# A change to a kernel

A Trainium2 kernel in raw Bass. Each change is traced through the code before it is run; then its result is given, and at the end why.

## The inputs

From the reference program:

~~~python
kernel_name = 'mk_macaron_d2_jaxref_r8_c2bab6'
~~~

The reference program's inputs, by name, type and shape:

~~~text
L0_attn_x: float32 [4, 1024, 128]
L0_attn_qkv_w: float32 [384, 128]
L0_attn_qkv_b: float32 [384]
L0_attn_proj_w: float32 [128, 128]
L0_attn_proj_b: float32 [128]
L0_ffn_W_r: float32 [128, 128]
L0_ffn_W_k: float32 [128, 128]
L0_ffn_W_v: float32 [128, 128]
L0_ffn_mu_r: float32 [128]
L0_ffn_mu_k: float32 [128]
L1_attn_Wq: float32 [128, 128]
L1_attn_bq: float32 [128]
L1_attn_Wk: float32 [128, 128]
L1_attn_bk: float32 [128]
L1_attn_Wv: float32 [128, 128]
L1_attn_bv: float32 [128]
L1_attn_Wo: float32 [128, 128]
L1_attn_bo: float32 [128]
L1_ffn_norm_scale: float32 [128]
L1_ffn_w_router: float32 [8, 128]
L1_ffn_w_up: float32 [8, 512, 128]
L1_ffn_w_down: float32 [8, 128, 256]
~~~

## The kernel

This version passes the check below. Parts that the changes do not touch are left out, as marked.

~~~python
from contextlib import ExitStack
from itertools import chain
import numpy as np
import concourse.bass as bass
from concourse import mybir
F32 = mybir.dt.float32
BF16 = mybir.dt.bfloat16
I32 = mybir.dt.int32
U32 = mybir.dt.uint32
ALU = mybir.AluOpType
ACT_FN = mybir.ActivationFunctionType
AX_X = mybir.AxisListType.X
P = 128
BATCH, SEQ, DIM = 4, 1024, 128
TOKENS = BATCH * SEQ
TILES = TOKENS // P
TPB = SEQ // P
BANK = 512
TPG = BANK // P
GROUPS = TILES // TPG
HEADS, HD = 16, 8
EXPERTS, TOPK, HIDDEN = 8, 2, 256
LN_EPS, RMS_EPS = 1e-5, 1e-6
SLOT_TILES = TOKENS * TOPK // P + EXPERTS - 1
SLOTS = SLOT_TILES * P
EXPERT_COLS = 2 * HIDDEN + HIDDEN // P * DIM
Q_PARTS = (0, 0, 1, 1, 0, 2)
K_PARTS = (0, 1, 0, 1, 2, 0)
QK_ROWS = len(Q_PARTS) * HD
MAX_ROWS = 2
MAX_SCORE = 60.0
STACK = 64
PAIRS = HEADS // 2
HEADS_PER_GROUP = 4
class Step:
    def __init__(self, issue):
        self.issue, self.raises = issue, []
    def then_inc(self, sem, by):
        self.raises.append((sem, by))
class Queue:
    def __init__(self):
        self.steps, self.registers = [], {}
    def put(self, issue):
        self.steps.append(Step(issue))
        return self.steps[-1]
    def issue_all(self, engine):
        for step in self.steps:
            instruction = step.issue(engine)
            for sem, by in step.raises:
                instruction.then_inc(sem, by)
    def only_if(self, flag, body):
        def issue(engine):
            with engine.If(engine.value_load(flag, min_val=0, max_val=1) != 0):
                body.issue_all(engine)
        self.put(issue)
    def wait_ge(self, *a):
        return self.put(lambda e: e.wait_ge(*a))
    def dma_start(self, *a, **k):
        return self.put(lambda e: e.dma_start(*a, **k))
    def indirect_dma_start(self, *a, **k):
        return self.put(lambda e: e.indirect_dma_start(*a, **k))
    def matmul(self, *a, **k):
        return self.put(lambda e: e.matmul(*a, **k))
    def load_offset(self, key, offset):
        def issue(e):
            self.registers[key] = e.value_load(offset, min_val=0, max_val=(EXPERTS - 1) * EXPERT_COLS)
        self.put(issue)
    def matmul_by_expert(self, out, stationary, moving, width, key, start=True, stop=True):
        return self.put(lambda e: e.matmul(out, stationary, moving[:, bass.ds(self.registers[key], width)],
                                           start=start, stop=stop))
    def transpose(self, *a, **k):
        return self.put(lambda e: e.transpose(*a, **k))
    def activation(self, *a, **k):
        return self.put(lambda e: e.activation(*a, **k))
    def memset(self, *a, **k):
        return self.put(lambda e: e.memset(*a, **k))
    def tensor_copy(self, *a, **k):
        return self.put(lambda e: e.tensor_copy(*a, **k))
    def tensor_scalar(self, *a, **k):
        return self.put(lambda e: e.tensor_scalar(*a, **k))
    def tensor_tensor(self, *a, **k):
        return self.put(lambda e: e.tensor_tensor(*a, **k))
    def scalar_tensor_tensor(self, *a, **k):
        return self.put(lambda e: e.scalar_tensor_tensor(*a, **k))
    def tensor_tensor_scan(self, *a, **k):
        return self.put(lambda e: e.tensor_tensor_scan(*a, **k))
    def tensor_reduce(self, *a, **k):
        return self.put(lambda e: e.tensor_reduce(*a, **k))
    def reciprocal(self, *a, **k):
        return self.put(lambda e: e.reciprocal(*a, **k))
    def bn_stats(self, *a, **k):
        return self.put(lambda e: e.bn_stats(*a, **k))
    def bn_aggr(self, *a, **k):
        return self.put(lambda e: e.bn_aggr(*a, **k))
class Program:
    def __init__(self, nc):
        self.sbuf_tensor, self.psum_tensor = nc.sbuf_tensor, nc.psum_tensor
        self.semaphore, self.dram_tensor = nc.semaphore, nc.dram_tensor
        self.tensor, self.vector, self.scalar, self.gpsimd, self.sync = (Queue() for _ in range(5))
    def build(self, nc):
        with nc.Block() as block:
            block.tensor(self.tensor.issue_all)
            block.vector(self.vector.issue_all)
            block.scalar(self.scalar.issue_all)
            block.gpsimd(self.gpsimd.issue_all)
            block.sync(self.sync.issue_all)
class Signal:
    def __init__(self, nc, ctx, name):
        self.sem, self.count, self.name = ctx.enter_context(nc.semaphore(name)), 0, name
    def after(self, instruction, by=1):
        instruction.then_inc(self.sem, by)
        self.count += by
        return (self, self.count)
def wait(engine, *marks):
    for mark in marks:
        if mark is not None:
            engine.wait_ge(mark[0].sem, mark[1])
class Ring:
    def __init__(self, banks):
        self.banks, self.free, self.n = list(banks), [None] * len(banks), -1
    def take(self):
        self.n = (self.n + 1) % len(self.banks)
        return self.n, self.banks[self.n], self.free[self.n]
    def narrow(self, engine, other, banks):
        wait(engine, *self.free)
        wait(other, *self.free)
        self.banks, self.free, self.n = list(banks), [None] * len(banks), -1
class Stage:
    def __init__(self, core, name):
        self.core, self.nc, self.name, self.ctx = core, core.nc, name, ExitStack()
        ctx = core.ctx
        self.pe = Signal(self.nc, ctx, f"{name}_pe")
        self.dve = Signal(self.nc, ctx, f"{name}_dve")
        self.act = Signal(self.nc, ctx, f"{name}_act")
        self.pool = Signal(self.nc, ctx, f"{name}_pool")
        self.dmas = []
    def sbuf(self, name, shape, dtype=F32):
        return self.ctx.enter_context(self.nc.sbuf_tensor(f"{self.name}_{name}", shape, dtype))
    def dma_signal(self, name):
        s = Signal(self.nc, self.core.ctx, f"{self.name}_{name}")
        self.dmas.append(s)
        return s
    def close(self):
        for engine in self.core.engines:
            for s in (self.pe, self.dve, self.act, self.pool, *self.dmas):
                if s.count:
                    wait(engine, (s, s.count))
        self.ctx.close()
PRODUCT, LONG_PRODUCT, OTHER = "uses the tensor engine", "fills the time of two such pieces", "uses others only"
class Side:
    def __init__(self):
        self.work = []
        self.rest = 0
    def add(self, work, first=False):
        one = [work, next(work)]
        self.work.insert(0 if first else len(self.work), one)
        return one
    def piece(self, one):
        try:
            one[1] = next(one[0])
        except StopIteration:
            self.work.remove(one)
    def run(self):
        products = 0
        for one in self.work[:2]:
            kind = one[1]
            if kind != OTHER:
                products += 1
                if self.rest or products > 1:
                    continue
            self.piece(one)
            if kind == LONG_PRODUCT:
                self.rest = 2
        self.rest = max(0, self.rest - 1)
    def finish(self, one):
        while one in self.work:
            self.piece(one)
    def finish_all(self):
        while self.work:
            self.finish(self.work[0])
class Core:
    def __init__(self, nc, ctx):
        self.nc, self.ctx = nc, ctx
        self.engines = (nc.tensor, nc.vector, nc.scalar, nc.gpsimd, nc.sync)
    def sbuf(self, name, shape, dtype=F32):
        return self.ctx.enter_context(self.nc.sbuf_tensor(name, shape, dtype))
def take_statistics(core, st, group, ready):
    wait(core.nc.vector, ready)
    for t in range(group * TPG, (group + 1) * TPG):
        m = st.dve.after(core.nc.vector.bn_stats(out=core.stats[:, t, :], in_=core.x[:, t, :]))
    wait(core.nc.vector, m)
    for t in range(group * TPG, (group + 1) * TPG):
        st.dve.after(core.nc.vector.bn_aggr(out=core.moments[:, t, :], in_=core.stats[:, t, :]))
def norm_factors(core, st, with_rms=False):
    nc = core.nc
    V = nc.vector
    var, std, fix = (st.sbuf(f"ln_{k}", [P, TILES]) for k in ("var", "std", "fix"))
    st.rstd = st.sbuf("rstd", [P, TILES])
    def chained(instruction):
        m = st.dve.after(instruction)
        wait(V, m)
        return m
    def inverse_root(m, out):
        wait(nc.scalar, m)
        m = st.act.after(nc.scalar.activation(std[:, :], var[:, :], ACT_FN.Sqrt))
        wait(V, m)
        chained(V.reciprocal(out, std[:, :]))
        chained(V.tensor_tensor(fix[:, :], var[:, :], out, ALU.mult))
        chained(V.tensor_tensor(fix[:, :], fix[:, :], out, ALU.mult))
        chained(V.tensor_scalar(fix[:, :], fix[:, :], -0.5, 1.5, ALU.mult, ALU.add))
        return chained(V.tensor_tensor(out, out, fix[:, :], ALU.mult))
# ... lines 212 to 214 left out
        st.scale_rms = st.sbuf("rms_scale", [P, TILES])
# ... lines 216 to 220 left out
def normalised(core, st, group, out, factors_ready, free=None):
    V = core.nc.vector
    wait(V, factors_ready, free)
    for i in range(TPG):
        t = group * TPG + i
        m = st.dve.after(V.tensor_scalar(out[:, i, :], core.x[:, t, :], core.moments[:, t, 0:1], st.rstd[:, t:t + 1],
                                         ALU.subtract, ALU.mult))
    return m
def to_channels(core, st, ring, source, ready, out, engine):
    nc = core.nc
    slot, bank, free = ring.take()
    wait(nc.tensor, free, ready)
    for i in range(TPG):
        m = nc.tensor.transpose(core.ps[:, bank, i * P:(i + 1) * P], source[:, i, :], core.ident[:, :])
# ... lines 235 to 242 left out
def channel_mix(core, name, w, mu_r, mu_k):
    nc = core.nc
    T, V, A, G = nc.tensor, nc.vector, nc.scalar, nc.gpsimd
    st = Stage(core, name)
    ring = Ring(range(8))
    m_factors = norm_factors(core, st)
    xt = st.sbuf("xt", [P, BATCH, 1 + SEQ])
    m_zero = st.pool.after(G.memset(xt[:, :, 0:1], 0.0))
    rest = st.sbuf("rest", [P, 2])
# ... lines 252 to 259 left out
    NB = 2
# ... lines 261 to 265 left out
        slot, bank, free = ring.take()
# ... lines 267 to 279 left out
    def normalise(g):
        if g < GROUPS:
            m_xn[g] = normalised(core, st, g, xn[:, g % NB, :, :], m_factors, m_xn_read.get(g - NB))
    def turn(g):
        if g < GROUPS:
            b, at = g // 2, (g % 2) * BANK
            m_xn_read[g], m_xt[g] = to_channels(core, st, ring, xn[:, g % NB, :, :], m_xn[g],
                                                xt[:, b, 1 + at:1 + at + BANK], "act")
# ... lines 288 to 290 left out
    for g in range(GROUPS):
        b, at = g // 2, (g % 2) * BANK
        turn(g + 1)
        slot, bank, free = ring.take()
# ... lines 295 to 301 left out
        slot, bank, free = ring.take()
        wait(T, free)
        for i in range(TPG):
            o = core.ps[:, bank, i * P:(i + 1) * P]
            T.matmul(o, xt[:, b, 1 + at + i * P:1 + at + (i + 1) * P], mixed[:, 0, :], start=True, stop=False)
            m = T.matmul(o, xt[:, b, at + i * P:at + (i + 1) * P], mixed[:, 1, :], start=False, stop=True)
        m = st.pe.after(m)
        wait(A, m, m_value_free.get(g - NB))
# ... lines 310 to 319 left out
def project_group(core, st, ring, heads_out, ready, group, weights, bias_rows, scratch, scratch_free):
    nc = core.nc
    T, V = nc.tensor, nc.vector
    slot, bank, free = ring.take()
# ... lines 324 to 328 left out
    m = ring.free[slot] = st.dve.after(V.tensor_copy(scratch, core.ps[:, bank, :]))
    yield PRODUCT
    slot, bank, free = ring.take()
    wait(T, free, m)
    for i in range(TPG):
        m = T.matmul(core.ps[:, bank, i * P:(i + 1) * P], scratch[:, i * P:(i + 1) * P], weights, start=True, stop=True)
    m_scratch = m = st.pe.after(m)
    xg = core.x[:, group * TPG:(group + 1) * TPG, :]
# ... lines 337 to 340 left out
    m_added = st.pool.after(nc.gpsimd.tensor_tensor(xg, xg, bias_rows[:, None, :].broadcast_to([P, TPG, DIM]), ALU.add))
    return m_read, m_scratch, m_added
def load_stacks(core, signal, parts, qk, stack):
    for s in range(2):
        for row, part in enumerate(K_PARTS if qk else Q_PARTS):
            src = parts[qk, part].rearrange("(r s d) t -> s d r t", s=2, d=HD)[s]
            rows = slice(s * STACK + row * HD, s * STACK + (row + 1) * HD)
            m = signal.after(core.nc.sync.dma_start(stack[rows, s, :, :] if qk else stack[rows, :, :], src), 16)
    return m
def softmax_attention(core, w, dram):
    nc = core.nc
    T, V, A, G, S = nc.tensor, nc.vector, nc.scalar, nc.gpsimd, nc.sync
    st = Stage(core, "attn")
    VW = HD + 1
    HALVES = SEQ // BANK
    LAG, NP = 2, 3
    HEAD_GROUPS = HEADS // HEADS_PER_GROUP
    SCORE_BANKS, PV_BANK, AUX_BANKS = ((0, 1), (2, 3), (4, 5)), 6, (7,)
    qs = st.sbuf("q_stack", [P, 2, PAIRS, SEQ], BF16)
    ks = st.sbuf("k_stack", [P, 2, 2, PAIRS, SEQ], BF16)
    v = st.sbuf("v", [P, 2, TPB, HEADS, VW])
    probs = st.sbuf("probs", [P, NP, HEADS_PER_GROUP * BANK])
    xn = st.sbuf("xn", [P, TPG, DIM])
    xt = st.sbuf("xt", [P, SEQ])
    t_cos, t_sin = (st.sbuf(k, [P, BANK]) for k in ("t_cos", "t_sin"))
    roped, square = (st.sbuf(k, [P, 2, BANK]) for k in ("roped", "square"))
    parts = st.sbuf("parts", [P, 2, 3, BANK], BF16)
    k_norms = st.sbuf("k_norms", [P, HALVES])
    k_top, k_of = st.sbuf("k_top", [P, 1]), st.sbuf("k_of", [P, HEADS])
    q_norm = st.sbuf("q_norm", [P, TPB, HEADS])
    upper, lower, width, neg_max = (st.sbuf(k, [P, HEADS, TPB]) for k in ("upper", "lower", "width", "neg_max"))
    lowest = st.sbuf("lowest", [P, 1])
    wide = st.sbuf("wide", [P, BATCH], I32)
    half_max = st.sbuf("half_max", [P, HEADS, TPB, HALVES])
    max_parts = st.sbuf("max_parts", [P, 2, P], BF16)
# ... lines 376 to 383 left out
    m_factors = norm_factors(core, st)
    wait(V, core.m_rope)
    def blank_stacks(buffer):
        ones = float(np.frombuffer(np.array([0x3F80, 0x3F80], np.uint16).tobytes(), np.float32)[0])
        def fill(rows, stacks, value):
            m = st.pool.after(G.memset(stacks[rows].rearrange("p r t -> p (r t)").bitcast(F32), value))
            wait(G, m)
            return m
        fill(slice(0, P), qs[:, buffer, :, :], 0.0)
        for s in range(2):
            fill(slice((1 - s) * STACK, (2 - s) * STACK), ks[:, buffer, s, :, :], 0.0)
            m = fill(slice(s * STACK + 32, (s + 1) * STACK), ks[:, buffer, s, :, :], ones)
        return m
    m_blank = {0: blank_stacks(0)}
    ring = Ring(range(8))
    own_head = core.own_block[:, :].rearrange("p (h c) -> p h c", c=HD + 1)[:, :, 0]
    m_stack_free, m_v_free = [None, None], [None, None]
    m_stack, m_v, m_max, m_xt = {}, {}, {}, {}
    m_xn_read, m_xt_read, m_squared, m_parts_stored = {}, None, [None, None], [None, None]
    m_norms = None
    def rows_in(b):
        for half in range(HALVES):
            g = HALVES * b + half
            m = normalised(core, st, g, xn[:, :, :], m_factors, m_xn_read.get(g - 1))
            yield PRODUCT
            wait(V, m_xt_read)
            m_xn_read[g], m_xt[b, half] = to_channels(core, st, ring, xn[:, :, :], m,
                                                      xt[:, half * BANK:(half + 1) * BANK], "dve")
    def project(b):
        turns = [(qk, half) for qk in range(2) for half in range(HALVES)]
        m_rotated, m_square = {}, {}
        def rotate(i):
            nonlocal m_xt_read
            qk, half = turns[i]
            cols = slice(half * BANK, (half + 1) * BANK)
            for which in range(2):
                yield LONG_PRODUCT
                slot, bank, free = ring.take()
                wait(T, free, m_xt[b, half])
                m = m_xt_read = st.pe.after(T.matmul(core.ps[:, bank, :], w["qk"][:, 2 * qk + which, :], xt[:, cols],
                                                     start=True, stop=True))
                wait(V, m, m_rotated.get(i - 1))
                table, dst = ((core.cos, t_cos), (core.sin, t_sin))[which]
                m = ring.free[slot] = st.dve.after(V.scalar_tensor_tensor(
                    dst[:, :], core.ps[:, bank, :], w["qk_bias"][:, 2 * qk + which:2 * qk + which + 1],
                    table[:, cols], ALU.add, ALU.mult))
            wait(G, m)
            m_rotated[i] = st.pool.after(G.tensor_tensor(roped[:, i % 2, :], t_cos[:, :], t_sin[:, :], ALU.add))
        def split(i):
            qk, half = turns[i]
            cols = slice(half * BANK, (half + 1) * BANK)
            k = i % 2
            wait(V, m_rotated[i], m_squared[k])
            m = m_square[i] = st.dve.after(V.tensor_tensor(square[:, k, :], roped[:, k, :], roped[:, k, :], ALU.mult))
            wait(V, m, m_parts_stored[k])
            for part in range(3):
                m = st.dve.after(V.tensor_copy(parts[:, k, part, :], roped[:, k, :]))
                wait(V, m)
                if part < 2:
                    m = st.dve.after(V.tensor_tensor(roped[:, k, :], roped[:, k, :], parts[:, k, part, :], ALU.subtract))
                    wait(V, m)
            wait(S, m, m_stack.get(b - 2))
            m_parts_stored[k] = parts_dma[k].after(
                S.dma_start(dram["parts"][b % 2, qk, :, :, cols].rearrange("k p t -> p k t"), parts[:, k, :, :]), 16)
        def norms(i):
            nonlocal m_norms
            qk, half = turns[i]
            k = i % 2
            slot, bank, free = ring.take()
            wait(T, free, m_square[i])
            if qk:
                m = m_squared[k] = st.pe.after(T.matmul(core.ps[:, bank, :], core.same_head[:, :], square[:, k, :],
                                                        start=True, stop=True))
                wait(V, m, m_norms)
                m_norms = ring.free[slot] = st.dve.after(V.tensor_reduce(k_norms[:, half:half + 1],
                                                                        core.ps[:, bank, :], AX_X, ALU.max))
                return
            for j in range(TPG):
                m = T.matmul(core.ps[:, bank, j * HEADS:(j + 1) * HEADS], square[:, k, j * P:(j + 1) * P], own_head,
                             start=True, stop=True)
            m = m_squared[k] = st.pe.after(m)
            wait(V, m)
            m_norms = ring.free[slot] = st.dve.after(V.tensor_copy(
                q_norm[:, half * TPG:(half + 1) * TPG, :].rearrange("p t h -> p (t h)"),
                core.ps[:, bank, 0:TPG * HEADS]))
        yield from rotate(0)
        for i in range(len(turns)):
            if i + 1 < len(turns):
                yield from rotate(i + 1)
            yield OTHER
            split(i)
            yield LONG_PRODUCT if turns[i][0] else PRODUCT
            norms(i)
            if i % HALVES == HALVES - 1:
                fill_stacks(b, turns[i][0])
    def values(b):
        nonlocal m_xt_read
        wait(V, m_v_one)
        for half in range(HALVES):
            yield LONG_PRODUCT
            slot, bank, free = ring.take()
            wait(T, free, m_xt[b, half])
            for i in range(TPG):
                at = half * BANK + i * P
                m = T.matmul(core.ps[:, bank, i * P:(i + 1) * P], xt[:, at:at + P], w["v"], start=True, stop=True)
            m_xt_read = m = st.pe.after(m)
            wait(V, m, m_v_free[b % 2])
            m_v[b] = ring.free[slot] = st.dve.after(V.tensor_tensor(
                v[:, b % 2, half * TPG:(half + 1) * TPG, :, 0:HD],
                core.ps[:, bank, :].rearrange("p (t h d) -> p t h d", t=TPG, h=HEADS),
                w["v_bias"].rearrange("p (h d) -> p h d", h=HEADS)[:, None, :, :].broadcast_to([P, TPG, HEADS, HD]),
                ALU.add))
    def fill_stacks(b, qk):
        wait(S, *m_parts_stored, m_stack_free[b % 2], m_blank[b % 2])
        m_stack[b] = load_stacks(core, stack_dma[b % 2], dram["parts"][b % 2], qk,
                                 (ks[:, b % 2, :, :, :] if qk else qs[:, b % 2, :, :]))
    def true_maxima(b):
        pe, dve = Signal(nc, core.ctx, f"max_pe{b}"), Signal(nc, core.ctx, f"max_dve{b}")
        products, reductions = Queue(), Queue()
        turns = [(pair, qt, s, half) for pair in range(PAIRS) for qt in range(TPB) for s in range(2)
                 for half in range(HALVES)]
        m_reduced = {}
        for i, (pair, qt, s, half) in enumerate(turns):
            rows = slice(s * STACK, s * STACK + QK_ROWS)
            bank = AUX_BANKS[i % len(AUX_BANKS)]
            wait(products, m_reduced.get(i - len(AUX_BANKS)))
            m = pe.after(products.matmul(core.ps[:, bank, :], qs[rows, b % 2, pair, qt * P:(qt + 1) * P],
                                         ks[rows, b % 2, s, pair, half * BANK:(half + 1) * BANK], start=True, stop=True))
            wait(reductions, m)
            m_reduced[i] = dve.after(reductions.tensor_reduce(half_max[:, 2 * pair + s, qt, half:half + 1],
                                                              core.ps[:, bank, :], AX_X, ALU.max))
        wait(reductions, m_reduced[len(turns) - 1])
        m = dve.after(reductions.tensor_reduce(
            neg_max[:, :, :].rearrange("p h q -> p (h q)"), half_max[:, :, :, :].rearrange("p h q k -> p (h q) k"),
            AX_X, ALU.max, negate=True))
        wait(products, m)
        return products, reductions
    def chained(instruction):
        m = st.dve.after(instruction)
        wait(V, m)
        return m
    def shifts(b):
        SAMPLE = BANK // (HEADS_PER_GROUP * TPB)
        yield PRODUCT
        wait(V, m_norms)
        chained(V.tensor_reduce(k_top[:, :], k_norms[:, :], AX_X, ALU.max))
        m = chained(V.tensor_scalar(k_of[:, :], own_head, k_top[:, 0:1], 1.0 / HD, ALU.mult, ALU.mult))
        slot, bank, free = ring.take()
        wait(T, free, m)
        m = st.pe.after(T.matmul(core.ps[:, bank, 0:HEADS], core.ones_f[:, :], k_of[:, :], start=True, stop=True))
        wait(V, m)
        ring.free[slot] = chained(V.tensor_tensor(
# ... lines 536 to 538 left out
        for s, first in ((s, first) for s in range(2) for first in range(0, PAIRS, HEADS_PER_GROUP)):
            yield PRODUCT
            slot, bank, free = ring.take()
            wait(T, free, m_stack[b])
# ... lines 543 to 561 left out
        slot, bank, free = ring.take()
# ... lines 563 to 567 left out
        products, reductions = true_maxima(b)
# ... lines 569 to 571 left out
        slot, bank, free = ring.take()
        m = st.pe.after(T.transpose(core.ps[:, bank, 0:P], neg_max[:, :, :].rearrange("p h q -> p (h q)"),
                                    core.ident[:, :]))
        wait(V, m, (max_store, max_store.count) if max_store.count else None)
        chained(V.tensor_copy(max_parts[:, 0, :], core.ps[:, bank, 0:P]))
        m = ring.free[slot] = st.dve.after(V.tensor_tensor(max_parts[:, 1, :], core.ps[:, bank, 0:P],
# ... lines 578 to 581 left out
        for s in range(2):
            first = s * STACK + QK_ROWS
            src = dram["maxima"][b].rearrange("k (r s j) q -> s k r (j q)", s=2, j=TPB)[s]
            m_max[b] = max_load.after(S.dma_start(qs[first:first + MAX_ROWS, b % 2, :, :], src), 16)
    def prepare(b, pause):
        yield from rows_in(b)
        yield from project(b)
        yield from values(b)
        for _ in range(pause):
            yield OTHER
        yield from shifts(b)
# ... lines 593 to 596 left out
    def scores_and_exp(n, b, group, half, kt):
        if kt == group == half == 0:
            wait(T, m_max[b])
        for e in range(2):
            k = (2 * n + e) % len(SCORE_BANKS)
            pair = 2 * group + e
            wait(T, slot_free[k])
            for s in range(2):
                m = T.matmul(core.ps[:, SCORE_BANKS[k][s], :], ks[:, b % 2, s, pair, kt * P:(kt + 1) * P],
                             qs[:, b % 2, pair, half * BANK:(half + 1) * BANK], start=True, stop=True)
            m = m_stack_free[b % 2] = st.pe.after(m)
            wait(A, m, m_pv.get(n - NP) if e == 0 else None)
            slot_free[k] = st.act.after(A.activation(
                probs[:, n % NP, 2 * e * BANK:2 * (e + 1) * BANK],
                core.ps[:, SCORE_BANKS[k][0]:SCORE_BANKS[k][1] + 1, :].rearrange("p a n -> p (a n)"), ACT_FN.Exp,
                scale=HD ** -0.5))
        m_exp[n] = slot_free[k]
    def weighted_sums(n, b, group, half, kt):
        wait(T, m_exp[n], *((m_v[b], pv_free[0]) if kt == 0 else ()))
        for j in range(HEADS_PER_GROUP):
            m = T.matmul(core.ps[32 * j:32 * j + VW, PV_BANK, :], v[:, b % 2, kt, HEADS_PER_GROUP * group + j, :],
                         probs[:, n % NP, j * BANK:(j + 1) * BANK], start=kt == 0, stop=kt == TPB - 1)
        m_pv[n] = m_v_free[b % 2] = st.pe.after(m)
        if kt == TPB - 1:
            side.add(divide(m_pv[n], b, group, half), first=True)
    def divide(m, b, group, half):
        k = (HALVES * group + half) % 2
        wait(V, m, m_sums_read[k])
        m = pv_free[0] = st.dve.after(V.tensor_copy(sums[:, k, :], core.ps[:, PV_BANK, :]))
        yield PRODUCT
        slot, bank, free = ring.take()
        wait(T, m, free)
# ... lines 629 to 633 left out
        m = st.dve.after(V.reciprocal(inv[:, k, :, :], got[:, :, :, HD]))
        wait(V, m, m_heads_read[half] if group == 0 else None)
        out = heads_out[:, half, :, group * 32:(group + 1) * 32].rearrange("p t (j d) -> p t j d", d=HD)
        m = ring.free[slot] = st.dve.after(V.tensor_tensor(
            out, got[:, :, :, 0:HD], inv[:, k, :, :, None].broadcast_to([P, TPG, HEADS_PER_GROUP, HD]), ALU.mult))
        if group == HEAD_GROUPS - 1:
            yield PRODUCT
            g = HALVES * b + half
            m_heads_read[half], m_scratch[0], m = yield from project_group(
                core, st, ring, heads_out[:, half, :, :], m, g, w["proj"], w["proj_bias"], scratch[:, :], m_scratch[0])
            yield OTHER
            yield OTHER
            take_statistics(core, st, g, m)
    for _ in prepare(0, 0):
        pass
    ring.narrow(T, V, AUX_BANKS)
    m_pv_zero = st.dve.after(V.memset(core.ps[:, PV_BANK, :], 0.0))
    wait(T, m_pv_zero)
    m_blank[1] = blank_stacks(1)
    side, ahead = Side(), None
    steps = [(b, group, half, kt) for b in range(BATCH) for group in range(HEAD_GROUPS) for half in range(HALVES)
             for kt in range(TPB)]
    for n in range(len(steps) + LAG):
        if n < len(steps):
            if steps[n][1:] == (0, 0, 0):
                side.finish(ahead)
                b = steps[n][0]
                ahead = side.add(prepare(b + 1, 10)) if b + 1 < BATCH else None
            scores_and_exp(n, *steps[n])
        if n >= LAG:
            weighted_sums(n - LAG, *steps[n - LAG])
        side.run()
    side.finish_all()
    st.close()
def experts(core, name, w, dram):
    nc = core.nc
    T, V, A, G, S = nc.tensor, nc.vector, nc.scalar, nc.gpsimd, nc.sync
    st = Stage(core, name)
    SCORE = 7
    ring = Ring(range(SCORE))
    m_factors = norm_factors(core, st, with_rms=True)
    xl, xr = st.sbuf("xl", [P, TILES, DIM]), st.sbuf("xr", [P, TILES, DIM])
    token_dma = st.dma_signal("token_store")
    rows = dram["tokens"].rearrange("(t p) c -> p t c", p=P)
    NX = 3
    xrt = st.sbuf("xrt", [P, NX, BANK])
    m_xl, m_xrt, m_score = {}, {}, {}
    def router(g):
        wait(T, m_xrt[g])
        for i in range(TPG):
            at = (g * TPG + i) * EXPERTS
            m = T.matmul(core.ps[:, SCORE, at:at + EXPERTS], xrt[:, g % NX, i * P:(i + 1) * P], w["router"],
                         start=True, stop=True)
        m_score[g] = st.pe.after(m)
    def normalise(g):
        if g < GROUPS:
            m_xl[g] = normalised(core, st, g, xl[:, g * TPG:(g + 1) * TPG, :], m_factors)
    normalise(0)
    normalise(1)
    for g in range(GROUPS):
        tiles = slice(g * TPG, (g + 1) * TPG)
        normalise(g + 2)
        wait(A, m_xl[g])
# ... lines 697 to 708 left out
    def wide(k, dtype=F32):
        return st.sbuf(k, N8, dtype)
    def bc(narrow):
        return narrow[:, :, None].broadcast_to(N8)
    def v_(instruction):
        m = st.dve.after(instruction)
        wait(V, m)
        return m
    score, key, scored2 = wide("score"), wide("key"), wide("scored2")
# ... lines 718 to 736 left out
    both = wide("both", BF16)
# ... lines 738 to 796 left out
    CHUNK = 16
# ... lines 798 to 803 left out
    CR, CT = [P, CHUNK, P], [P, CHUNK, SLOT_TILES]
    for k in range(TILES * TOPK // CHUNK):
# ... lines 806 to 815 left out
        m_weight = st.pool.after(G.tensor_tensor(tile_value[:, k % 2, :, 1, :], tile_hot[:, k % 2, :, :],
                                                 weight_c[:, :, None].broadcast_to(CT), ALU.mult))
        wait(T, m_row, m_weight, free_l if k == 0 else None)
        for i in range(CHUNK):
            n = k * CHUNK + i
# ... lines 821 to 839 left out
    NG, NB = 6, 3
# ... lines 841 to 847 left out
    XT, UP, HT, DOWN = (0, 1), (2, 3), (4, 5), (6, 7)
# ... lines 849 to 852 left out
    def gather(j):
        wait(G, m_xt.get(j - NG))
        m_g[j] = gather_dma[j % NG].after(G.indirect_dma_start(
            out=gathered[:, j % NG, :], out_offset=None, in_=dram["tokens"],
            in_offset=bass.IndirectOffsetOnAxis(ap=src_i[:, j:j + 1], axis=0)), 16)
    def turn(j):
        wait(T, m_g[j], m_gt.get(j - 2))
        m_xt[j] = st.pe.after(T.transpose(core.ps[:, XT[j % 2], 0:P], gathered[:, j % NG, :], core.ident[:, :]))
        wait(V, m_xt[j], m_up.get(j - NB))
        m_gt[j] = st.dve.after(V.tensor_copy(gt[:, j % NB, :], core.ps[:, XT[j % 2], 0:P]))
    def up(j):
        wait(T, m_gt[j], m_h.get(j - 2), m_silu.get(j - 2))
        bank = UP[j % 2]
        m_up[j] = st.pe.after(T.matmul_by_expert(core.ps[:, bank, :], gt[:, j % NB, :], w["all"], 2 * HIDDEN, j))
        wait(A, m_up[j], m_h.get(j - NB))
        m_silu[j] = st.act.after(A.activation(silu[:, j % NB, :], core.ps[:, bank, HIDDEN:2 * HIDDEN], ACT_FN.Silu))
        wait(V, m_silu[j], m_htp.get(j - NB))
        m_h[j] = st.dve.after(V.tensor_tensor(h[:, j % NB, :], core.ps[:, bank, 0:HIDDEN], silu[:, j % NB, :], ALU.mult))
    def turn_hidden(j):
        wait(T, m_h[j], m_ht.get(j - 2))
        bank = HT[j % 2]
        for k in range(2):
            m = T.transpose(core.ps[:, bank, k * P:(k + 1) * P], h[:, j % NB, k * P:(k + 1) * P], core.ident[:, :])
        m_htp[j] = st.pe.after(m)
        wait(A, m_htp[j], m_down.get(j - NB))
        m_ht[j] = st.act.after(A.activation(ht[:, j % NB, :], core.ps[:, bank, 0:HIDDEN], ACT_FN.Copy))
    def down(j):
        wait(T, m_ht[j], m_y.get(j - 2))
        bank = DOWN[j % 2]
        for k in range(2):
            m = T.matmul_by_expert(core.ps[:, bank, 0:DIM], ht[:, j % NB, k * P:(k + 1) * P],
                                   w["all"][:, 2 * HIDDEN + k * DIM:], DIM, j, start=k == 0, stop=k == 1)
        m_down[j] = st.pe.after(m)
        free = (scatter_dma[j % NG], scatter_dma[j % NG].count) if j >= NG else None
        wait(A, m_down[j], free)
        m_y[j] = st.act.after(A.activation(y[:, j % NG, :], core.ps[:, bank, 0:DIM], ACT_FN.Copy,
                                           scale=listed[:, 1, j:j + 1]))
    def scatter(j):
        wait(G, m_y[j])
        scatter_dma[j % NG].after(G.indirect_dma_start(
            out=dram["routed"], out_offset=bass.IndirectOffsetOnAxis(ap=dst_i[:, j:j + 1], axis=0),
            in_=y[:, j % NG, :], in_offset=None), 16)
    AHEAD = 4
# ... lines 896 to 920 left out
    NK = 4
# ... lines 922 to 936 left out
def linear_attention(core, w, dram):
    nc = core.nc
    T, V, A, G, S = nc.tensor, nc.vector, nc.scalar, nc.gpsimd, nc.sync
    st = Stage(core, "lin")
    VW, PAD = HD + 1, P // HEADS_PER_GROUP
    HEAD_GROUPS = HEADS // HEADS_PER_GROUP
    SCORE_BANKS, OUT_BANKS, AUX_BANKS = (0, 1, 2, 3), (4, 5), (6, 7)
    NQ, NS = 3, 5
# ... lines 945 to 950 left out
    xn, xt = st.sbuf("xn", [P, 2, TPG, DIM]), st.sbuf("xt", [P, 2, BANK])
    z, e, ln, rest = (st.sbuf(n, [P, 2, BANK]) for n in ("z", "e", "ln", "rest"))
    parts = st.sbuf("parts", [P, 2, 3, BANK], BF16)
    scores = st.sbuf("scores", [P, NS, BANK])
    state, update = st.sbuf("state", [P, 2, HEADS, VW]), st.sbuf("update", [P, 2, HEADS, VW])
# ... lines 956 to 962 left out
    def blank_stacks(n):
        G.memset(ks[:, n, :, :, :].rearrange("p s r t -> p (s r t)").bitcast(F32), 0.0)
        return st.pool.after(G.memset(qs[:, n, :, :].rearrange("p r t -> p (r t)").bitcast(F32), 0.0))
    m_blank = {0: blank_stacks(0)}
    for bank in OUT_BANKS:
# ... lines 968 to 977 left out
    m_xn_read, m_xt_read, m_rest_read, m_k_read, m_parts = {}, {}, {}, {}, {}
# ... lines 979 to 981 left out
    m_group_end = {}
    def prepare(g):
        n = g % NQ
        m = normalised(core, st, g, xn[:, g % 2, :, :], m_factors, m_xn_read.get(g - 2))
        yield PRODUCT
        wait(A, m_xt_read.get(g - 2))
        m_xn_read[g], m_xt = to_channels(core, st, ring, xn[:, g % 2, :, :], m, xt[:, g % 2, :], "act")
        yield PRODUCT
# ... lines 990 to 1003 left out
        slot, bank, free = ring.take()
# ... lines 1005 to 1008 left out
        m_xt_read[g] = m = st.pe.after(m)
# ... lines 1010 to 1015 left out
        engine, done = (G, V), (st.pool, st.dve)
# ... lines 1017 to 1026 left out
        for i in (1, 0):
            wait(engine[i], *m_rest[i])
            m = done[i].after(engine[i].tensor_tensor(rest[:, i, :], ln[:, i, :], rest[:, i, :], ALU.add))
            wait(V, m, m_group_end.get(g - NQ) if i == 0 else m_k_read.get(g - 2))
            m_value[i] = m_rest_read[g, i] = st.dve.after(V.scalar_tensor_tensor(
                dst[i], z[:, i, :], 0.0, rest[:, i, :], ALU.max, ALU.add))
            yield OTHER
        m_q[g] = m_value[0]
        def rounded(i, part):
            if part == 0:
                wait(A, (parts_dma[i], parts_dma[i].count) if parts_dma[i].count else None)
            wait(A, m_value[i])
            m_part[i] = st.act.after(A.activation(parts[:, i, part, :], rest[:, i, :] if part else dst[i], ACT_FN.Copy))
        def less(i, part):
            wait(engine[i], m_part[i], m_rest_read[g, i])
            m_value[i] = done[i].after(engine[i].tensor_tensor(
                rest[:, i, :], rest[:, i, :] if part else dst[i], parts[:, i, part, :], ALU.subtract))
        def stored(i):
            m_parts_made[g, i] = m_part[i]
            wait(S, m_part[i], m_stack.get(g - NQ))
            m_parts[g, i] = parts_dma[i].after(S.dma_start(dram["lin_parts"][n, i].rearrange("k p t -> p k t"),
                                                           parts[:, i, :, :]), 16)
# ... lines 1049 to 1053 left out
        slot, bank, free = ring.take()
# ... lines 1055 to 1076 left out
    def fill_stacks(g):
        wait(S, m_parts[g, 0], m_parts[g, 1], m_group_scored.get(g - NQ), m_blank[g % NQ])
        n = g % NQ
        for qk, stack in ((0, qs[:, n, :, :]), (1, ks[:, n, :, :, :])):
            m_stack[g] = load_stacks(core, stack_dma[n], dram["lin_parts"][n], qk, stack)
    m_masked, m_av, m_inter, m_state = {}, {}, {}, {}
    score_free, out_free = [None] * len(SCORE_BANKS), [None] * 2
    def own_scores(n, g, c, gr):
        bank = SCORE_BANKS[n % len(SCORE_BANKS)]
        wait(T, score_free[n % len(SCORE_BANKS)], m_stack[g] if c == gr == 0 else None)
        by_act = n % 2
        tokens = slice(c * P, (c + 1) * P)
# ... lines 1089 to 1097 left out
        engine = A if by_act else V
        wait(engine, m, m_av.get(n - NS))
        if by_act:
            m = st.act.after(A.activation(scores[:, n % NS, :], core.ps[:, bank, :], ACT_FN.Relu))
# ... lines 1102 to 1107 left out
    def weighted_sums(n, g, c, gr):
        u = g * TPG + c
        out = core.ps[:, OUT_BANKS[u % 2], gr * P:(gr + 1) * P]
        first = u % TPB == 0
        wait(T, out_free[u % 2] if gr == 0 else None, None if first else m_state[u], m_q[g])
        if not first:
            for j in range(HEADS_PER_GROUP):
                m = T.matmul(out[PAD * j:PAD * j + VW, :], state[:, u % 2, gr * HEADS_PER_GROUP + j, :],
                             q[:, g % NQ, c * P:(c + 1) * P], start=True, stop=False)
            m_inter[u] = st.pe.after(m)
        wait(T, m_masked[n], m_v[g])
        for j in range(HEADS_PER_GROUP):
            m = T.matmul(out[PAD * j:PAD * j + VW, :], v[:, g % NQ, c, gr * HEADS_PER_GROUP + j, :],
                         scores[:, n % NS, j * P:(j + 1) * P], start=first, stop=True)
        m_av[n] = m_group_end[g] = st.pe.after(m)
# ... lines 1123 to 1126 left out
        slot, bank, free = ring.take()
# ... lines 1128 to 1141 left out
    def finish(u, n):
        g, c = divmod(u, TPG)
        wait(V, m_av[n], m_sums_read.get(u - 2))
        m = out_free[u % 2] = st.dve.after(V.tensor_copy(sums[:, u % 2, :], core.ps[:, OUT_BANKS[u % 2], :]))
        yield PRODUCT
        slot, bank, free = ring.take()
        wait(T, m, free)
        for i in range(HEAD_GROUPS):
            mm = T.transpose(core.ps[:, bank, i * P:(i + 1) * P], sums[:, u % 2, i * P:(i + 1) * P], core.ident[:, :])
        m = m_sums_read[u] = st.pe.after(mm)
        got = core.ps[:, bank, :].rearrange("p (h c) -> p h c", c=PAD)
        wait(V, m)
        m = st.dve.after(V.reciprocal(inv[:, u % 2, :], got[:, :, HD]))
        wait(V, m, m_heads_read.get(g - 2))
        m = ring.free[slot] = st.dve.after(V.tensor_tensor(
            heads_out[:, g % 2, c, :].rearrange("p (h d) -> p h d", h=HEADS), got[:, :, 0:HD],
            inv[:, u % 2, :, None].broadcast_to([P, HEADS, HD]), ALU.mult))
        if c == TPG - 1:
            yield PRODUCT
            marks = yield from project_group(core, st, ring, heads_out[:, g % 2, :, :], m, g, w["qkvo"][:, 3, :],
                                             w["o_bias"], scratch[:, :], m_scratch[0])
            m_heads_read[g], m_scratch[0], m_added[g] = marks
            yield OTHER
            yield OTHER
            take_statistics(core, st, g, m_added[g])
# ... lines 1167 to 1176 left out
    LAG, START = 3, 1
    side, ahead = Side(), None
# ... lines 1179 to 1195 left out
def macaron_kernel(bass_nc, t, stages=6, first=0):
    nc = Program(bass_nc)
    with ExitStack() as ctx:
        core = Core(nc, ctx)
        S, V, G = nc.sync, nc.vector, nc.gpsimd
        core.x = core.sbuf("x", [P, TILES, DIM])
        core.ps = ctx.enter_context(nc.psum_tensor("ps", [P, 8, BANK], F32))
        load = Stage(core, "load")
        done = load.dma_signal("in")
        def loaded(name, shape, dtype=F32):
            buf = core.sbuf("c_" + name, shape, dtype)
            done.after(nc.scalar.dma_start(buf[:], t[name]), 16)
            return buf
# ... lines 1209 to 1213 left out
        core.ident = loaded("ident", [P, P])
        mix_w = loaded("mix_w", [P, 3, DIM])
        mus = loaded("mus", [P, 2])
        core.causal = loaded("causal", [P, P])
        core.own_block = loaded("own_block", [P, HEADS * (HD + 1)])
        core.head_in_4 = loaded("head_in_4", [P, HEADS_PER_GROUP])
        core.slot_tile = loaded("slot_tile", [P, SLOT_TILES])
        core.spare_row = loaded("spare_row", [P, SLOT_TILES])
        core.iota_p = loaded("iota_p", [P, P])
        core.lane1 = loaded("lane1", [P, 1])
        core.same_head = loaded("same_head", [P, P])
        core.rev_expert = loaded("rev_expert", [P, EXPERTS])
        core.number1 = loaded("number1", [P, TILES * TOPK])
# ... lines 1227 to 1236 left out
        core.before = core.sbuf("before_bf", [P, P], BF16)
        core.ones_bf = core.sbuf("ones_bf", [P, P], BF16)
        core.ones_f = core.sbuf("ones_f", [P, P])
        load.pool.after(G.memset(core.ones_f[:, :], 1.0))
        core.stats = core.sbuf("stats", [P, TILES, 6])
        core.moments = core.sbuf("moments", [P, TILES, 2])
        core.zeros = core.sbuf("zeros", [P, TILES * EXPERTS])
# ... lines 1244 to 1251 left out
        dram = {
            "parts": nc.dram_tensor("qk_parts", [2, 2, 3, P, SEQ], BF16, kind="Internal").ap(),
            "lin_parts": nc.dram_tensor("lin_qk_parts", [3, 2, 3, P, BANK], BF16, kind="Internal").ap(),
            "maxima": nc.dram_tensor("row_maxima", [BATCH, 2, P, P], BF16, kind="Internal").ap(),
            "tokens": nc.dram_tensor("tokens", [TOKENS, DIM], F32, kind="Internal").ap(),
            "routed": nc.dram_tensor("routed", [TOKENS * TOPK + SLOTS, DIM], F32, kind="Internal").ap(),
        }
        mix = [mix_w[:, i, :] for i in range(3)]
        with ExitStack() as rope_ctx:
            core.cos = rope_ctx.enter_context(nc.sbuf_tensor("cos", [P, SEQ], F32))
            core.sin = rope_ctx.enter_context(nc.sbuf_tensor("sin", [P, SEQ], F32))
# ... lines 1263 to 1273 left out
        with ExitStack() as late:
            expert_w = late.enter_context(nc.sbuf_tensor("expert_w", [P, EXPERTS, EXPERT_COLS], F32))
# ... lines 1276 to 1296 left out
def constants():
# ... lines 1298 to 1307 left out
    return {
        "cos": np.tile(cos.T, (HEADS, 1)).astype(f), "sin": np.tile((sin * sign).T, (HEADS, 1)).astype(f),
# ... lines 1310 to 1314 left out
        "slot_tile": np.tile(ar(SLOT_TILES, dtype=f), (P, 1)), "spare_row": spare.astype(f),
        "iota_p": np.tile(ar(P, dtype=f), (P, 1)), "lane1": ar(1, P + 1, dtype=f)[:, None],
        "number1": (ar(TILES * TOPK)[None, :] * P + ar(P)[:, None] + 1).astype(f),
        "same_head": (head[:, None] == head[None, :]).astype(f),
        "rev_expert": np.tile(ar(EXPERTS, 0, -1, dtype=f), (P, 1)),
    }
def layout(i):
# ... lines 1322 to 1324 left out
    a = {k: np.asarray(v) for k, v in i.items()}
    def cols(*ws):
        return c(np.stack([w.T for w in ws], axis=1))
    def rows(*bs):
        return c(np.broadcast_to(np.stack(bs)[None], (P, len(bs), DIM)))
# ... lines 1330 to 1344 left out
def kernel(**inputs):
    import concourse.bacc as _bacc
    from concourse.bass_utils import run_bass_kernel_spmd as _run
    nc = _bacc.Bacc("TRN2", target_bir_lowering=False, num_devices=1)
    arrays = {**layout(inputs), **constants()}
    t = {n: nc.dram_tensor("in_" + n, a.shape, mybir.dt.from_np(a.dtype), kind="ExternalInput").ap()
         for n, a in arrays.items()}
    t["out"] = nc.dram_tensor("out_0", (TOKENS, DIM), F32, kind="ExternalOutput").ap()
    macaron_kernel(nc, t)
    r = _run(nc, [{"in_" + n: a for n, a in arrays.items()}], core_ids=[0])
    return r.results[0]["out_0"].reshape(BATCH, SEQ, DIM)
~~~

## The check

Each version is built for the chip and then run in the instruction-level simulator with its race detector on. The run must end, and the outputs must be finite and agree with the reference within bounds. A version can fail by a data race, a semaphore race, a deadlock, NaN or inf, wrong values, a read of memory that it has not written, or a refusal by the build. The simulator fills memory that was never written with NaN and refuses most reads of bytes that still belong to an earlier tile.

## Change 1, to the kernel above

~~~diff
--- before.py
+++ after.py
@@ -146,11 +146,10 @@
                 if s.count:
                     wait(engine, (s, s.count))
         self.ctx.close()
-PRODUCT, LONG_PRODUCT, OTHER = "uses the tensor engine", "fills the time of two such pieces", "uses others only"
+PRODUCT, SAME_BANK, OTHER = "uses the tensor engine", "goes on with the bank of its last piece", "uses others only"
 class Side:
     def __init__(self):
         self.work = []
-        self.rest = 0
     def add(self, work, first=False):
         one = [work, next(work)]
         self.work.insert(0 if first else len(self.work), one)
@@ -161,17 +160,14 @@
         except StopIteration:
             self.work.remove(one)
     def run(self):
+        works = sorted(self.work, key=lambda one: one[1] != SAME_BANK)[:2]
         products = 0
-        for one in self.work[:2]:
-            kind = one[1]
-            if kind != OTHER:
+        for one in works:
+            if one[1] != OTHER:
                 products += 1
-                if self.rest or products > 1:
+                if products > 1:
                     continue
             self.piece(one)
-            if kind == LONG_PRODUCT:
-                self.rest = 2
-        self.rest = max(0, self.rest - 1)
     def finish(self, one):
         while one in self.work:
             self.piece(one)
@@ -353,6 +349,7 @@
     st = Stage(core, "attn")
     VW = HD + 1
     HALVES = SEQ // BANK
+    PAUSE = 3
     LAG, NP = 2, 3
     HEAD_GROUPS = HEADS // HEADS_PER_GROUP
     SCORE_BANKS, PV_BANK, AUX_BANKS = ((0, 1), (2, 3), (4, 5)), 6, (7,)
@@ -396,6 +393,7 @@
         return m
     m_blank = {0: blank_stacks(0)}
     ring = Ring(range(8))
+    PIECES = (slice(0, BANK // 2), slice(BANK // 2, BANK))
     own_head = core.own_block[:, :].rearrange("p (h c) -> p h c", c=HD + 1)[:, :, 0]
     m_stack_free, m_v_free = [None, None], [None, None]
     m_stack, m_v, m_max, m_xt = {}, {}, {}, {}
@@ -417,11 +415,14 @@
             qk, half = turns[i]
             cols = slice(half * BANK, (half + 1) * BANK)
             for which in range(2):
-                yield LONG_PRODUCT
+                yield PRODUCT
                 slot, bank, free = ring.take()
                 wait(T, free, m_xt[b, half])
-                m = m_xt_read = st.pe.after(T.matmul(core.ps[:, bank, :], w["qk"][:, 2 * qk + which, :], xt[:, cols],
-                                                     start=True, stop=True))
+                for piece in PIECES:
+                    if piece.start:
+                        yield SAME_BANK
+                    m = m_xt_read = st.pe.after(T.matmul(core.ps[:, bank, piece], w["qk"][:, 2 * qk + which, :],
+                                                         xt[:, cols][:, piece], start=True, stop=True))
                 wait(V, m, m_rotated.get(i - 1))
                 table, dst = ((core.cos, t_cos), (core.sin, t_sin))[which]
                 m = ring.free[slot] = st.dve.after(V.scalar_tensor_tensor(
@@ -449,11 +450,15 @@
             nonlocal m_norms
             qk, half = turns[i]
             k = i % 2
+            yield PRODUCT
             slot, bank, free = ring.take()
             wait(T, free, m_square[i])
             if qk:
-                m = m_squared[k] = st.pe.after(T.matmul(core.ps[:, bank, :], core.same_head[:, :], square[:, k, :],
-                                                        start=True, stop=True))
+                for piece in PIECES:
+                    if piece.start:
+                        yield SAME_BANK
+                    m = m_squared[k] = st.pe.after(T.matmul(core.ps[:, bank, piece], core.same_head[:, :],
+                                                            square[:, k, piece], start=True, stop=True))
                 wait(V, m, m_norms)
                 m_norms = ring.free[slot] = st.dve.after(V.tensor_reduce(k_norms[:, half:half + 1],
                                                                         core.ps[:, bank, :], AX_X, ALU.max))
@@ -472,18 +477,19 @@
                 yield from rotate(i + 1)
             yield OTHER
             split(i)
-            yield LONG_PRODUCT if turns[i][0] else PRODUCT
-            norms(i)
+            yield from norms(i)
             if i % HALVES == HALVES - 1:
                 fill_stacks(b, turns[i][0])
     def values(b):
         nonlocal m_xt_read
         wait(V, m_v_one)
         for half in range(HALVES):
-            yield LONG_PRODUCT
+            yield PRODUCT
             slot, bank, free = ring.take()
             wait(T, free, m_xt[b, half])
             for i in range(TPG):
+                if i == TPG // 2:
+                    yield SAME_BANK
                 at = half * BANK + i * P
                 m = T.matmul(core.ps[:, bank, i * P:(i + 1) * P], xt[:, at:at + P], w["v"], start=True, stop=True)
             m_xt_read = m = st.pe.after(m)
@@ -658,7 +664,7 @@
             if steps[n][1:] == (0, 0, 0):
                 side.finish(ahead)
                 b = steps[n][0]
-                ahead = side.add(prepare(b + 1, 10)) if b + 1 < BATCH else None
+                ahead = side.add(prepare(b + 1, PAUSE)) if b + 1 < BATCH else None
             scores_and_exp(n, *steps[n])
         if n >= LAG:
             weighted_sums(n - LAG, *steps[n - LAG])
~~~

### Trace

1. The diff, hunk by hunk.
- Constants and `Side.__init__`: `LONG_PRODUCT` becomes `SAME_BANK`; `self.rest` goes.
- `Side.run`: picks two works, those whose next piece is `SAME_BANK` first; one tensor-engine piece per call.
- `PAUSE = 3`, `PIECES = (0:256, 256:512)`.
- `rotate`: one 512-column matmul becomes two of 256 columns in one bank, with a yield between.
- `norms`: becomes a generator; the `qk` matmul is split the same way.
- `project`: `yield from norms(i)`.
- `values`: a yield at `i == 2` between four matmuls into one bank.
- `softmax_attention` loop: `prepare(b + 1, PAUSE)` for 10.

2. Names. `LONG_PRODUCT` is used in `run`, `rotate`, `project` and `values`; each printed use is replaced. The left-out lines of `shifts` and `prepare` cannot be searched for it. `linear_attention` uses `Side()` and `PRODUCT`, `OTHER` in its printed lines. `self.rest` has no other printed use. `PIECES` is assigned before any generator body runs, since `prepare(0, 0)` is called later.

3. The new yield inside a held bank. After `ring.narrow(T, V, AUX_BANKS)` the ring has one bank, 7, with `free = [None]`. `take()` returns slot 0, bank 7 and `free[0]`, the mark last stored by an evacuation. If another work takes bank 7 between two pieces of `rotate`, it receives the stale mark, since `ring.free[slot]` is assigned only after the second piece. Its matmul would then overwrite columns that rotate has not yet read. Can this occur?

4. Run `Side.run` by hand with work = [divide, prepare], prepare at `SAME_BANK`, divide at `PRODUCT`. The key is False for prepare and True for divide, so prepare sorts first: works = [prepare, divide]. Prepare: products = 1, `piece` runs, the second matmul and the evacuation are issued, and `ring.free[0]` is set. Divide: its kind is `PRODUCT`, products = 2, skipped. So prepare's bank is finished before divide takes it.

5. The opposite order inside one call: works = [divide(PRODUCT), prepare(PRODUCT)]. Divide runs one piece, prepare is skipped. With divide at `OTHER` and prepare at `PRODUCT`: divide's piece runs, then prepare takes the bank and stops at `SAME_BANK`. The next call sorts prepare first. The list `works` is a copy, so removal during the loop does no harm. Could divide, with kind read at loop time as `one[1]`, take the bank after prepare runs a first piece in the same call? Prepare's PRODUCT counts 1, so divide's PRODUCT is 2 and is skipped; if divide is at `OTHER`, its piece must not take the bank. In `project_group` the two `OTHER` yields are followed by `yield OTHER` and `take_statistics`, which take no bank.

6. The order with `side.add(..., first=True)`. `add` executes `next(work)`, the first piece of divide, at once: `wait(V, m, m_sums_read[k])` and a copy from bank 6 into `sums`, then `yield PRODUCT`. No ring take. This can fall between rotate's pieces, as `weighted_sums` precedes `side.run()`. It touches V and bank 6 only; harmless. `ahead = side.add(prepare(b + 1, PAUSE))` runs `normalised` only, up to the first PRODUCT yield.

7. The `finish` route. `side.finish(ahead)` runs prepare to its end alone while divide may remain. Is divide possibly between pieces that hold the bank? Divide's printed pieces take, use and free inside one segment: from `yield PRODUCT` through `ring.free[slot] = ...`. `project_group` holds `slot` across no printed yield: the first bank gets `ring.free[slot]` before `yield PRODUCT`, the second take is in the segment after. Lines 337 to 340 are left out; they are unchanged, and a yield there holding a bank cannot be ruled in. Divide never yields `SAME_BANK`, so only prepare holds a bank. `finish_all` begins with work[0]; at that point prepare has been finished (`ahead` is None for b = 3), so no half-filled bank remains.

8. Three works in the list: a new divide every 8 steps, inserted at 0. If an older divide remains, work = [divide2, divide1, prepare], and `[:2]` would skip prepare. With `SAME_BANK` sorted first before the cut, prepare is still taken. The cut comes after `sorted`, so this closes.

9. Hidden state across the new yields. In `rotate`, `m_xt_read` is assigned by each piece. `rows_in` and `rotate` are the same generator, so no reader comes between. In `norms`, `m_squared[k]` is overwritten by the second piece's mark before `split(i+2)` waits on it. `m` is local in each generator; `wait(V, m, ...)` takes the second matmul's mark, and PE matmuls complete in program order per the Trainium skill's TensorE page, so the first half has landed too.

10. PSUM flags. Both halves use `start=True` in one bank. The second clears the bank's written bits, not data, as the PSUM page says, and the first half was a finished group (`stop=True`). Does any open group share the bank? Bank 7 belongs to the ring; `weighted_sums` accumulates in bank 6, scores in 0 to 5. Score and weighted-sum matmuls issued between the pieces go to those other banks. Nothing accumulates across the yield in bank 7. The V reads of bank 7 start after the second matmul, and the first matmul waited on `free`; between pieces no V instruction reads bank 7, by steps 4 to 7.

11. `true_maxima` uses `AUX_BANKS`, bank 7, through `only_if`. It stands inside `shifts`, after `values` finishes in the same generator, so no split product is open there. The wait lines around it are left out but unchanged.

12. The first `prepare(0, 0)` runs alone with eight banks; each split takes one slot and frees it. At `narrow`, all `free` marks are waited on. `values` yields at i = 2 with `slot, bank` local; all four matmuls precede `m_xt_read`. `wait(V, m_v_one)` is unaffected.

13. `norms` now yields `PRODUCT` before `take`. Slices are legal: `xt[:, cols][:, piece]` is [128, 256]; PSUM output 256 columns lies in one bank.

14. Pace and deadlock. Waits are emitted in Python order on each queue, and each waits for a mark already issued, so no mark is in the future. Does `PAUSE = 3` expose `shifts`? It waits `m_stack[b]` on T before the products; a shorter pause makes T idle, not wrong. The stack buffer b % 2 is filled after `m_stack_free[b % 2]`, recorded at fill time; the previous reader batch b-2 is wholly issued by then, since prepare(b) starts at batch b-1 step 0. `m_v_free[b % 2]` is different: with LAG 2, `weighted_sums` of batch b-2 has two steps left at that moment. `values` comes many calls later, after rows, rotations and norms, each call issuing at most one product; those two steps are long issued. `probs` and `sums` are untouched.

15. Is divide delayed so that `heads_out` or `pv_free` goes wrong? The `sums` copy is immediate in `add`. `m_sums_read[k]` is set in divide's second piece and read by the divide two later, 16 steps on. Divide holds index 0 unless prepare is at `SAME_BANK`, so it loses at most every second call; a divide with group 0 needs one product call, and the last about three. It ends within 8 steps.

16. The riskiest access is bank 7 held across `SAME_BANK`; `sorted(self.work, key=lambda one: one[1] != SAME_BANK)` with `products > 1` closes it. The forecast is a pass, with unseen lines of `project_group` and `shifts` as the remainder.

Verdict before the run: it passes the check (chance of passing: 88 in 100).

### Result

The version passed the check.

## Why change 1 passed

A near version failed with a data race:

~~~text
PsumBankConflict: PSUM bank conflict (core 0): DVE READ(ps) and the earlier PE WRITE(ps) both use PSUM bank 7, partitions 0-31, and nothing orders them: the earlier instruction is PE instruction #419 and engine DVE is only synchronized with PE instructions through #410.
Prior Instruction I-1159 :  PE Matmult out=[dt.float32@ps_set+3840:[[4096, 128], [1, 256]]] in=[dt.float32@attn_xt_set+768:[[1024, 128], [1, 256]], dt.float32@c_qk_w_set+128:[[512, 128], [1, 128]]] start_tensor_calc=True stop_tensor_calc=True tile_size=(128, 128) tile_position=(0, 0)  update:S[attn_pe]++1
[cut]
~~~

From that version to this one:

~~~diff
--- before.py
+++ after.py
@@ -147,9 +147,8 @@
                     wait(engine, (s, s.count))
         self.ctx.close()
-PRODUCT, LONG_PRODUCT, OTHER = "uses the tensor engine", "fills the time of two such pieces", "uses others only"
+PRODUCT, SAME_BANK, OTHER = "uses the tensor engine", "goes on with the bank of its last piece", "uses others only"
 class Side:
     def __init__(self):
         self.work = []
-        self.rest = 0
     def add(self, work, first=False):
         one = [work, next(work)]
@@ -162,15 +161,12 @@
             self.work.remove(one)
     def run(self):
+        works = sorted(self.work, key=lambda one: one[1] != SAME_BANK)[:2]
         products = 0
-        for one in self.work[:2]:
-            kind = one[1]
-            if kind != OTHER:
+        for one in works:
+            if one[1] != OTHER:
                 products += 1
-                if self.rest or products > 1:
+                if products > 1:
                     continue
             self.piece(one)
-            if kind == LONG_PRODUCT:
-                self.rest = 2
-        self.rest = max(0, self.rest - 1)
     def finish(self, one):
         while one in self.work:
@@ -425,5 +421,5 @@
                 for piece in PIECES:
                     if piece.start:
-                        yield PRODUCT
+                        yield SAME_BANK
                     m = m_xt_read = st.pe.after(T.matmul(core.ps[:, bank, piece], w["qk"][:, 2 * qk + which, :],
                                                          xt[:, cols][:, piece], start=True, stop=True))
@@ -461,5 +457,5 @@
                 for piece in PIECES:
                     if piece.start:
-                        yield PRODUCT
+                        yield SAME_BANK
                     m = m_squared[k] = st.pe.after(T.matmul(core.ps[:, bank, piece], core.same_head[:, :],
                                                             square[:, k, piece], start=True, stop=True))
@@ -494,5 +490,5 @@
             for i in range(TPG):
                 if i == TPG // 2:
-                    yield PRODUCT
+                    yield SAME_BANK
                 at = half * BANK + i * P
                 m = T.matmul(core.ps[:, bank, i * P:(i + 1) * P], xt[:, at:at + P], w["v"], start=True, stop=True)
~~~

The change splits one product into two pieces with a yield between them, while the bank stays taken. After `ring.narrow(T, V, AUX_BANKS)` the ring is bank 7 alone, and `ring.free[slot]` is set only after the last piece. A second work that called `ring.take()` in the gap would get the old mark and write bank 7 over the first piece. The holder's next piece waits on no new mark, so PE would then write bank 7 with nothing ordering it against DVE's read of the second work's result.

The line that keeps this right is `works = sorted(self.work, key=lambda one: one[1] != SAME_BANK)[:2]`, together with `if products > 1: continue`. A work that holds the bank goes first and spends the call's one product, so a divide at `PRODUCT` is skipped.

The near version yielded plain `PRODUCT` at the split and walked `self.work[:2]` in list order, where divide is put first by `first=True`. Its message shows the result: the earlier write is a 256-column matmul from `attn_xt_set` and `c_qk_w_set`, a half product of `rotate`, into bank 7. DVE's read is ordered only through PE #410, while the write is #419. The reader is likely divide's read of its transposes; the message does not name it. The rule comes from the message and the PSUM page: two engines on one bank and quadrant need an order between them.

On a chip. No chip run of this version is shown, and a pass in the simulator leaves that open.

The trace in hindsight. The forecast was right. Steps 3 and 4 decided it: the stale `free[0]` mark, then the sort that runs the holder first.

Step 5 is false where it says that after the two `OTHER` yields, they "are followed by `yield OTHER` and `take_statistics`". Those two yields stand in `divide`, after `project_group` returns, and `take_statistics` follows them with no third `yield OTHER`. Its finding stands, since that tail takes no bank.

Step 7 rested on left-out lines of `project_group`, and step 11 on those of `shifts`. Step 15 judged divide's delay by estimate. The pass settles these for this schedule in the simulator only, and only on the branches that ran.

To carry over. When a generator piece is split so that a yield falls between taking a ring slot and setting `ring.free[slot]`, check that the scheduler cannot run another work's `take()` of that same slot in that gap, above all once the ring has been narrowed to one bank.
